# A change to a kernel

A Trainium2 kernel in raw Bass. Each change is traced through the code before it is run; then its result is given, and at the end why.

## The inputs

The reference program's inputs, by name, type and shape:

~~~text
x: float32 [6250, 256]
src: int32 [100000]
dst: int32 [100000]
edge_attr_64: float32 [100000, 64]
L0_gnn_Wq: float32 [256, 256]
L0_gnn_bq: float32 [256]
L0_gnn_Wk: float32 [256, 256]
L0_gnn_bk: float32 [256]
L0_gnn_Wv: float32 [256, 256]
L0_gnn_bv: float32 [256]
L0_gnn_We: float32 [256, 64]
L0_gnn_Wskip: float32 [256, 256]
L0_gnn_bskip: float32 [256]
L0_mix_Wq: float32 [256, 256]
L0_mix_bq: float32 [256]
L0_mix_Wk: float32 [256, 256]
L0_mix_bk: float32 [256]
L0_mix_Wv: float32 [256, 256]
L0_mix_bv: float32 [256]
L0_mix_Wo: float32 [256, 256]
L0_mix_bo: float32 [256]
L0_mix_W1: float32 [256, 1024]
L0_mix_b1: float32 [1024]
L0_mix_W2: float32 [1024, 256]
L0_mix_b2: float32 [256]
L0_mix_ln1_g: float32 [256]
L0_mix_ln1_b: float32 [256]
L0_mix_ln2_g: float32 [256]
L0_mix_ln2_b: float32 [256]
L0_ffn_Wr: float32 [256, 8]
L0_ffn_br: float32 [8]
L0_ffn_W1: float32 [8, 256, 256]
L0_ffn_b1: float32 [8, 256]
L0_ffn_g1: float32 [8, 256]
L0_ffn_be1: float32 [8, 256]
L0_ffn_m1: float32 [8, 256]
L0_ffn_v1: float32 [8, 256]
L0_ffn_W2: float32 [8, 256, 256]
L0_ffn_b2: float32 [8, 256]
L0_ffn_g2: float32 [8, 256]
L0_ffn_be2: float32 [8, 256]
L0_ffn_m2: float32 [8, 256]
L0_ffn_v2: float32 [8, 256]
L0_ffn_Wo: float32 [8, 256, 256]
L0_ffn_bo: float32 [8, 256]
~~~

## The kernel

This version passes the check below. Parts that the changes do not touch are left out, as marked.

~~~python
from contextlib import ExitStack
import numpy as np
import concourse.bass as bass
from concourse import mybir
# ... lines 5 to 10 stand in the diff
N, E_, D, ED = 6250, 100000, 256, 64
H, C = 8, 32
T = 125
NT, ET = N // T, E_ // T
BN = 2 * T
NB = N // BN
FF = 1024
NX = 8
LN_EPS, BN_EPS, Z_EPS, S_EPS = 1e-5, 1e-3, 1e-6, 1e-16
EP, E2 = ET // 2, 2 * T
SB = 18
STEPS = NB * SB
SU = 6
SI = STEPS // SU
assert STEPS >= EP + NT - 1 and SB % SU == 0
RK, R, RA, RP = 6, 6, 3, 6
CH = 16
CE = E_ // CH
CT = ET // CH
# ... lines 30 to 35 stand in the diff
KV = 128 + H // 2
CUTS = (slice(0, 112), slice(112, T))
WALK = STEPS + LAGQ + SU
BIG = 1.0e30
SCALE = float(C) ** -0.5
# ... lines 41 to 44 left out
def wait(eng, sem, value):
    if isinstance(value, int) and value <= 0:
        return
    eng.wait_ge(sem, value)
class Order:
    def __init__(self, eng, sem):
        self.eng, self.sem, self.n = eng, sem, 0
# ... lines 52 to 58 left out
def build(nc, a, out):
    ctx = ExitStack()
    with ctx:
        def sb(name, shape, dt=F32):
            return ctx.enter_context(nc.sbuf_tensor(name, shape, dt))
        def sem(name):
            return ctx.enter_context(nc.semaphore(name))
        def dram(name, shape, dt=F32):
            return nc.dram_tensor(name, shape, dt).ap()
# ... lines 68 to 73 stand in the diff
        early = ExitStack()
        with early:
            weights = early.enter_context(nc.sbuf_tensor("weights", [128, 12288], F32))
            region_r = early.enter_context(nc.sbuf_tensor("region_r", [128, ET * (RW + 2) + ROWS], F32))
# ... lines 78 to 80 left out
        sb("rows_tail", [128, ET * (RW + 2) + ROWS - 12288])
        parts_x = sb("parts_x", [128, 2, 2, 2, BN], F32R)
        parts_h = sb("parts_h", [128, 4, 2, 2, BN], F32R)
        sb("region_s_tail", [128, 11240 - 12 * 2 * BN])
        rec = region_r[0:T, 0:ET * RW].rearrange("p (e m) -> p e m", m=RW)
        src_t = region_r[0:T, ET * RW:ET * (RW + 1)].bitcast(I32)
        dst_t = region_r[0:T, ET * (RW + 1):ET * (RW + 2)].bitcast(I32)
        rows = region_r[0:T, ET * (RW + 2):ET * (RW + 2) + ROWS]
        cols = sb("cols", [128, COLS])
        bns = sb("bns", [128, 2, 2, 16])
        ident = sb("ident", [128, 128])
# ... lines 92 to 94 left out
        idx = sb("idx", [T, RK, 2], I32)
        kv_more = sb("kv_more", [128, 2, 2, 2 * D])
        part = sb("part", [T, 3, 2 * H])
        node = sb("node", [T, 1])
        node_i = sb("node_i", [T, 1], I32)
        walk_i = sb("walk_i", [SI, 3, SU], I32)
        walk_s = sb("walk_s", [SI, 6, SU])
        kvbd = sb("kvbd", [128, 2, KV])
# ... lines 103 to 106 left out
        fence = weights[0:H, 12014:12014 + 10 * CH].rearrange("p (k c) -> p k c", k=10)
# ... lines 108 to 110 left out
        wcat = weights[:, 0:2048].rearrange("p (c n) -> p c n", c=2)
        wmkv = weights[:, 2048:3072].rearrange("p (c n) -> p c n", c=2)
# ... lines 113 to 116 left out
        wmq = weights[:, 3072:3584].rearrange("p (c n) -> p c n", c=2)
        wmo = weights[:, 3584:4096].rearrange("p (c n) -> p c n", c=2)
        wm1 = weights[:, 4096:6144].rearrange("p (c n) -> p c n", c=2)
        wm2 = weights[:, 6144:8192].rearrange("p (c n) -> p c n", c=8)
        wx = [weights[:, 4096 * i:4096 * (i + 1)].rearrange("p (e c n) -> p e c n", e=NX, c=2) for i in range(3)]
        assert 3 * 4096 <= ET * (RW + 2) + R_BR
# ... lines 123 to 125 left out
        def carve(start, *shape, parts=128):
            size = int(np.prod(shape))
            if start is not None:
                used[0] = start
            at = used[0]
            used[0] += size
            assert used[0] <= 11240, used
            flat = region_s[0:parts, at:at + size]
            if len(shape) == 1:
                return flat
            names = "abcd"[:len(shape)]
            return flat.rearrange(f"p ({' '.join(names)}) -> p {' '.join(names)}",
                                  **{n: s for n, s in zip(names[:-1], shape[:-1])})
        skip_row = rows[:, R_GNN:R_GNN + D]
        x_all = region_x[0:T, 0:NT * D].rearrange("p (t d) -> p t d", t=NT)
        xstat = weights[0:T, 12014:12014 + 4 * NT].rearrange("p (t k) -> p t k", t=NT)
        xsix = weights[0:T, 12014 + 4 * NT:12014 + 4 * NT + 60].rearrange("p (t k) -> p t k", t=10)
        xn = carve(0, 2, D, parts=T)
        xnt = carve(None, 2, 2, T)
        kv = carve(None, 2, 2 * D, parts=T)
        xnb = carve(None, 2, D, parts=T)
        skp = carve(None, 2, D, parts=T)
        kt = carve(None, 2, D, parts=T)
        krelu = carve(None, 2, D, parts=T)
        kexp = carve(None, 2, D, parts=T)
# ... lines 151 to 156 stand in the diff
        mq, mqe, mqp = (carve(None, 2, BN) for _ in range(3))
        mat = carve(None, 2, BN)
        mx1 = carve(None, 2, D, parts=T)
        mx1t = carve(None, 2, BN)
        mh = carve(None, 8, BN)
        my = carve(None, 2, 2, D, parts=T)
        mout = rows[:, R_MKV:R_BO].rearrange("p (t d) -> p t d", t=2)
        mx2 = carve(None, 2, D, parts=T)
        rec_tail = rec[:, :, :].rearrange("p e m -> p (e m)")[:, ET * H:ET * RW]
        mxn = rec_tail[:, 0:4 * D].rearrange("p (u t d) -> p u t d", u=2, t=2)
        matn = rec_tail[:, 4 * D:6 * D].rearrange("p (t d) -> p t d", t=2)
        mden = rec_tail[:, 6 * D:6 * D + 4 * H].rearrange("p (o t h) -> p o t h", o=2, t=2)
        assert used[0] <= 8200
# ... lines 170 to 176 stand in the diff
        q_all = x_all
        tail = weights[:, 8192:12288]
        kg_a = tail[:, 0:3 * 4 * D].rearrange("p (r w d) -> p r w d", r=3, w=2)
        kg_b = region_r[:, ET * (RW + 2):ET * (RW + 2) + 4 * D].rearrange("p (w d) -> p w d", w=2)
        kg = [kg_a[:, r] for r in range(3)] + [kg_b] + [kv_more[:, r] for r in range(2)]
        att_b = weights[0:ED, 0:RP * E2].rearrange("p (r t) -> p r t", r=RP)
        hott = tail[0:T, 3072:3072 + RA * E2].rearrange("p (r n) -> p r n", r=RA)
        scores = rec[:, :, :].rearrange("p e m -> p (e m)")[:, 0:ET * H]
# ... lines 185 to 188 left out
        sc_d = [weights[:, 0:CUT].bitcast(I32), weights[:, 8192:8192 + CE - CUT + 1].bitcast(I32)]
        acc = region_x[0:T, :].rearrange("p (t f) -> p t f", t=NT)
        vg = carve(0, R, 2, D)
        pv = carve(None, R, 2, D + H + 1, parts=T)
        hot = carve(None, RA, 2, T, parts=T)
        assert used[0] <= 8200
        fres = carve(12 * 2 * BN, 2, 2, D, parts=T)
        fgn = fxn = carve(None, 2, D, parts=T)
        fx2 = carve(None, 2, 2, D, parts=T)
        fxh, fxl = (parts_x[:, i] for i in range(2))
        fh = carve(None, 2, 2, BN)
        fh1h, fh1l, fh2h, fh2l = (parts_h[:, i] for i in range(4))
        fw = carve(None, 2, 2, NX, parts=T)
        fwt = carve(None, 2, BN, parts=NX)
        fyb = carve(None, 2, 2, D, parts=T)
        psum = ctx.enter_context(nc.psum_tensor("psum", [128, 8, 512], F32))
# ... lines 205 to 216 left out
        m_q, m_exp, m_phi = sem("m_q"), sem("m_exp"), sem("m_phi")
        m_nd, m_an, m_att, m_at, m_o, m_x1 = sem("m_nd"), sem("m_an"), sem("m_att"), sem("m_at"), sem("m_o"), sem("m_x1")
        m_t, m_tc, m_h, m_hr, m_y, m_outr = sem("m_t"), sem("m_tc"), sem("m_h"), sem("m_hr"), sem("m_y"), sem("m_outr")
        m_stored, m_y_read, m_res_in = sem("m_stored"), sem("m_y_read"), sem("m_res_in")
# ... lines 221 to 227 stand in the diff
        turned, turned_out = sem("turned"), sem("turned_out")
        dst_in, mask_ready = sem("dst_in"), sem("mask_ready")
        fence_out, fence_in = sem("fence_out"), sem("fence_in")
        ends_ready, carry_ready, shifted, exped, back, back_out = (
# ... lines 232 to 250 left out
        def node_rows(t_expr, k=1):
            return bass.ds(t_expr * T, k * T)
        def tile_pair(ref, place):
            return ref[:, bass.ds(place, 2, CH), :]
        def before(b, e, d):
            if e >= d:
                return b, e - d
            return None if isinstance(b, int) and b == 0 else (b - 1, e - d + NX)
        def store_mix(eng, b):
            eng.wait_ge(m_outr, b + 1)
            eng.dma_start(res_d[bass.ds(b * BN, BN), :].rearrange("(t p) d -> p t d", p=T), mout[:, :, :]).then_inc(m_stored, 16)
        def twice(eng, n, body, order=()):
            body(0, 0)
            body(1, 1)
            for o in order:
                o.reset()
            with eng.Fori(1, n // 2) as it:
                body(it * 2, 0)
                body(it * 2 + 1, 1)
                for o in order:
                    o.reset()
            if n % 2:
                body(n - 1, 0)
                for o in order:
                    o.reset()
        @block.sync
        def _(sp):
# ... lines 278 to 281 left out
            sp.dma_start(ident[:, :], a["ident"]).then_inc(c_a, 16)
            sp.dma_start(wcat, a["w_gnn"].rearrange("(c p) n -> p c n", p=128)).then_inc(c_a, 16)
            sp.dma_start(wmkv, a["w_mkv"].rearrange("(c p) n -> p c n", p=128)).then_inc(c_a, 16)
            sp.dma_start(rows[:, :], a["rows"]).then_inc(c_a, 16)
            sp.dma_start(cols[:, :], a["cols"]).then_inc(c_a, 16)
            sp.dma_start(blockm[:, :], a["blockm"]).then_inc(c_a, 16)
# ... lines 288 to 293 stand in the diff
            sp.dma_start(walk[0:1, 1, LAGQ:LAGQ + STEPS], walk_d[1:2, :]).then_inc(walk_in, 16)
            sp.dma_start(walk[0:1, 2, LAGP:LAGP + STEPS], walk_d[2:3, :]).then_inc(walk_in, 16)
            with nc.allow_non_contiguous_dma(reason="one row to every partition"):
                sp.dma_start(jb_all, jb_d.rearrange("i s -> (i s)").partition_broadcast(T)).then_inc(walk_in, 16)
            def store_rows(tab, t, rows_of, u):
                for cut in CUTS:
                    sp.dma_start(tab[bass.ds(t * T + cut.start, cut.stop - cut.start), :], rows_of[cut]).then_inc(a_stored[u], 16)
# ... lines 301 to 308 left out
            twice(sp, NT, store_a)
            sp.wait_ge(mkv_done, NT)
            for to, n in ((kg_a.rearrange("p r w d -> p (r w d)"), 12), (kg_b.rearrange("p w d -> p (w d)"), 4),
                          (kv_more.rearrange("p r w d -> p (r w d)"), 8)):
                sp.dma_start(to[T:128], a["x"][0:3 * n, :].rearrange("(p r) d -> p (r d)", p=3)).then_inc(pad_in, 16)
# ... lines 314 to 324 left out
            def load_mix(b, u):
                wait(sp, m_x1, b - 1)
                sp.dma_start(mxt[:, u], xnt_d[:, :, bass.ds(b * BN, BN)].rearrange("c p n -> p c n")).then_inc(m_in[u], 16)
            def load_xn(b, u):
                wait(sp, m_x1, b - 1)
                for cut in CUTS:
                    sp.dma_start(mxn[cut, u], xn_d[bass.ds(b * BN, BN), :].rearrange("(t p) d -> p t d", p=T)[cut]).then_inc(m_xn_in[u], 16)
            def load_skip(b):
# ... lines 333 to 345 stand in the diff
                             kg[s % RK][:, :, D:2 * D]).then_inc(ve_stored[s % RK], 16)
            load_mix(0, 0)
# ... lines 348 to 372 stand in the diff
                sp.wait_ge(ve_stored[r], 16 * (STEPS // RK))
            dst_flat = a["dst"].rearrange("(c n) -> c n", c=CH)
            with nc.allow_non_contiguous_dma(reason="replicates dst over the heads"):
                for c in range(CH):
                    for piece, cut in zip(sc_d, (slice(0, CUT), slice(CUT - 1, CE))):
                        sp.dma_start(piece[c * H:(c + 1) * H, :],
                                     dst_flat[c:c + 1, cut].broadcast_to((H, cut.stop - cut.start))).then_inc(dst_in, 16)
                store_mix(sp, NB - 2)
                load_skip(NB - 1)
                store_mix(sp, NB - 1)
                sp.wait_ge(mask_ready, 1)
                sp.wait_ge(m_stored, 16 * NB)
# ... lines 385 to 387 left out
                sp.dma_start(fence[:, 0:4, :], fence_d.rearrange("k (c h) -> h k c", h=H)).then_inc(fence_in, 16)
                sp.wait_ge(carry_ready, 1)
                sp.dma_start(fence_d[0:2, :].rearrange("k (c h) -> h k c", h=H), fence[:, 8:10, :]).then_inc(fence_out, 16)
# ... lines 391 to 396 left out
            def d_body(it):
                for s in range(SU):
                    k = it * SU + s
                    wait(sp, pv_ready, k - R + 1)
                    sp.dma_start(vg[:, s], ve_d[bass.ds(k, 1)].rearrange("o p w d -> p (o w) d")).then_inc(v_in[s], 16)
# ... lines 402 to 404 left out
            sp.wait_ge(acc_done, STEPS)
            def load_res(b, u):
                if not (isinstance(b, int) and b < 2):
                    sp.wait_ge(f_xn, b - 1)
                sp.dma_start(fres[:, u], res_d[bass.ds(b * BN, BN), :].rearrange("(t p) d -> p t d", p=T)).then_inc(f_in[u], 16)
            def store_out(b, u):
                sp.wait_ge(f_outr, b + 1)
                sp.dma_start(out[bass.ds(b * BN, BN), :].rearrange("(t p) d -> p t d", p=T), fyb[:, u]).then_inc(f_stored[u], 16)
# ... lines 413 to 419 left out
            with sp.Fori(1, (NB - 2) // 2) as it:
                e_body(it * 2, 0)
                e_body(it * 2 + 1, 1)
            e_body(NB - 3, 0)
            store_out(NB - 2, 1)
            store_out(NB - 1, 0)
            sp.wait_ge(f_stored[0], 16 * ((NB + 1) // 2))
            sp.wait_ge(f_stored[1], 16 * (NB // 2))
        @block.gpsimd
        def _(pool):
            pool.dma_start(wz[:, :], a["dst_last"].broadcast_to((SI, EP))).then_inc(last_in, 16)
            nc.gpsimd.iota(wi[:, :], [[T, EP]], base=0, channel_multiplier=0).then_inc(walk_steps, 1)
# ... lines 432 to 437 stand in the diff
            def a_body(t, u):
                pool.wait_ge(xn_ready, t + 1)
                if not (isinstance(t, int) and t < 2):
                    pool.wait_ge(a_stored[u], (t - u) * 56)
                nc.gpsimd.tensor_tensor(xnb[:, u, :], xn[:, u, :], rows[:, R_BO:R_BO + D], ALU.add)
                x_t = x_all[:, bass.ds(t, 1), :].rearrange("p o d -> p (o d)")
                nc.gpsimd.tensor_tensor(x_t, x_t, skip_row, ALU.add).then_inc(xnb_ready, 1)
            twice(pool, NT, a_body)
            for u in range(2):
                pool.wait_ge(a_stored[u], 16 * 7 * (NT // 2))
            def b_body(b):
                for s in range(SB):
                    k, r = b * SB + s, s % RK
                    pool.wait_ge(idx_ready, k + 1)
                    wait(pool, ve_stored[r], (b * (SB // RK) + s // RK) * 16)
                    pool.sem_inc(gather_go, 1)
                    for w in range(2):
                        nc.gpsimd.indirect_dma_start(
                            kg[r][0:T, w, :], None, kv_tab, bass.IndirectOffsetOnAxis(idx[:, r, w:w + 1], 0)
                        ).then_inc(gathered[r], 16)
            b_body(0)
            with pool.Fori(1, NB) as b:
                b_body(b)
# ... lines 461 to 463 left out
        def _(pe):
            mm, tr = nc.tensor.matmul, nc.tensor.transpose
            pe.wait_ge(c_a, CONST_A)
            pe.wait_ge(zero_ready, 1)
            for c in range(2):
                mm(psum[:, 6 + c, 0:129], zero[:, 0:128], zero[:, :], start=True, stop=False)
            def mm3(to, lhs, rhs, start, stop):
                mm(to, lhs[0], rhs[0], start=start, stop=False)
                mm(to, lhs[0], rhs[1], start=False, stop=False)
                return mm(to, lhs[1], rhs[0], start=False, stop=stop)
            def turn(t, u):
                pe.wait_ge(xn_ready, t + 1)
                wait(pe, xnt_ready, t - 1)
                for c in range(2):
                    last = tr(psum[:, u, c * T:(c + 1) * T], xn[:, u, c * 128:(c + 1) * 128], ident[0:T, 0:T])
                last.then_inc(xn_turned, 1)
            def state(t, u):
                pe.wait_ge(kphi_ready, t + 1)
                for c in range(2):
                    last = mm(psum[:, 6 + c, 0:129], kphi[:, u, c * 128:(c + 1) * 128], vone[:, u, c, :],
                              start=False, stop=False)
                last.then_inc(state_done, 1)
            def a_body(t, u, first=False, last_tile=False):
                pe.wait_ge(xnt_low, t + 1)
                for half, (read, done) in enumerate(((sq_read, sq_done), (gnn_out, kv_done))):
# ... lines 489 to 495 left out
                    if half == 1 and not last_tile:
                        turn(t + 1, 1 - u)
# ... lines 498 to 506 left out
            turn(0, 0)
# ... lines 508 to 515 left out
            for c in range(2):
                last = mm(psum[:, 6 + c, 0:129], zero[:, 0:128], zero[:, :], start=False, stop=True)
            last.then_inc(state_done, 1)
            pe.wait_ge(c_b, CONST_B)
            pe.wait_ge(state_ready, 1)
            def eproj(k, s, turn_of):
                pe.wait_ge(att_in[s % RP], turn_of * 16)
                wait(pe, kv_added, k - 1)
# ... lines 524 to 529 stand in the diff
                wait(pe, mult_done, k - 1)
                for w in range(2):
                    last = mm(psum[0:T, 2 + s % 2, w * D:(w + 1) * D], hott[:, s % RA, w * T:(w + 1) * T],
                              q_all[:, bass.ds(j, 1), :].rearrange("p o d -> p (o d)"), start=True, stop=True)
                last.then_inc(q_done, 1)
            def mix(b, u, g):
                kind = g[0]
                if kind == "q":
# ... lines 538 to 544 stand in the diff
                    if o == 1:
                        last.then_inc(m_q, 1)
                elif kind == "attend":
# ... lines 548 to 561 stand in the diff
                    if t == 0:
                        pe.wait_ge(m_at, b + 1)
                    for c in range(2):
                        last = mm(psum[0:T, 7, t * D:(t + 1) * D], mat[:, c, t * T:(t + 1) * T], wmo[:, c, :],
                                  start=(c == 0), stop=(c == 1))
                    if t == 1:
                        last.then_inc(m_o, 1)
                elif kind == "turn1":
# ... lines 570 to 576 stand in the diff
                    pair, o = n // 2, n % 2
                    if n == 0:
                        pe.wait_ge(m_tc, b + 1)
                    if n == 2:
                        wait(pe, m_y_read, b)
                    if o == 0 and pair >= 2:
                        pe.wait_ge(m_hr, b * 4 + pair - 1)
                    for c in range(2):
                        last = mm(psum[:, 5 + pair % 2, o * BN:(o + 1) * BN], wm1[:, c, n * 128:(n + 1) * 128], mx1t[:, c, :],
                                  start=(c == 0), stop=(c == 1))
                    if o == 1:
                        last.then_inc(m_h, 1)
                elif kind == "down":
                    if g[1] == 0:
                        pe.wait_ge(m_hr, b * 4 + 4)
                    for i in range(g[1], g[2]):
                        t, n = i // 8, i % 8
                        last = mm(psum[0:T, 6, t * D:(t + 1) * D], mh[:, n, t * T:(t + 1) * T], wm2[:, n, :],
                                  start=(n == 0), stop=(n == 7))
                    if g[2] == 16:
# ... lines 597 to 603 stand in the diff
            def b_body(b, u):
                for s in range(SB):
                    k = b * SB + s
                    if s % SU == 0:
                        pe.load(regs, walk[0:1, 1, bass.ds(k, SU)])
# ... lines 609 to 614 stand in the diff
                        mix(b, u, mix_at[s])
            twice(pe, NB, b_body)
            pe.load(regs, walk[0:1, 1, STEPS:STEPS + SU])
# ... lines 618 to 623 stand in the diff
            for bt in range(CT):
                wait(pe, turned_out, bt - 3)
                tr(psum[:, bt % 4, 0:T], scores[:, bt * 128:(bt + 1) * 128], ident[0:T, 0:T]).then_inc(turned, 1)
            pe.wait_ge(exped, 1)
            for bt in range(CT):
# ... lines 629 to 631 left out
                tr(psum[0:T, bt % 4, 0:128], sc_a[:, bt * T:(bt + 1) * T], ident[:, :]).then_inc(back, 1)
            def sums(k, s):
# ... lines 634 to 637 left out
                for w in range(2):
                    last = mm(bank, hot[:, s % RA, w, :], pv[:, s, w, 0:PV], start=(w == 0), stop=(w == 1))
# ... lines 640 to 647 left out
            pe.wait_ge(acc_done, STEPS)
            def prelude(b, u):
                pe.wait_ge(f_xn, b + 1)
                wait(pe, f_tc, b)
                for t in range(2):
                    for c in range(2):
                        last = tr(psum[:, 6, c * BN + t * T:c * BN + (t + 1) * T], fxn[:, t, c * 128:(c + 1) * 128], ident[0:T, 0:T])
                last.then_inc(f_t, 1)
            def split_weights(b, e, i):
                if isinstance(b, int) and b == 0:
# ... lines 658 to 726 left out
            with pe.Fori(1, NB // 2) as it:
                e_body(it * 2, 0)
                e_body(it * 2 + 1, 1)
            e_body(NB - 1, 0, last_block=True)
            layer2(NB - 1, NX - 1)
            layer3(NB - 1, NX - 2)
            layer3(NB - 1, NX - 1)
        @block.scalar
        def _(act):
            copy, fn = nc.scalar.copy, nc.scalar.activation
            order = Order(act, act_o)
            def a_body(t, u):
                act.wait_ge(xn_turned, t + 1)
                wait(act, mkv_done, t - 1)
                if not (isinstance(t, int) and t < 2):
                    act.wait_ge(a_stored[u], (t - u) * 56)
                copy(xnt[:, u].rearrange("p c n -> p (c n)"), psum[:, u, 0:2 * T])
                copy(xnt_h[:, u].rearrange("p c n -> p (c n)"), psum[:, u, 0:2 * T]).then_inc(xnt_ready, 1)
                if not (isinstance(t, int) and t == 0):
                    phi_k(t - 1, 1 - u)
            def phi_k(t, u):
                act.wait_ge(kt_ready, t + 1)
                wait(act, kphi_ready, t - 1)
                fn(krelu[:, u, :], kt[:, u, :], ACT.Relu)
                fn(kexp[:, u, :], kt[:, u, :], ACT.Exp).then_inc(kexp_ready, 1)
            act.wait_ge(c_a, CONST_A)
            for half in range(2):
                cut = slice(half * 512, (half + 1) * 512)
                copy(wcat_p[0][:, :, cut], wcat[:, :, cut]).then_inc(wa_up, 1)
            copy(wmkv_p[0], wmkv).then_inc(wa_up, 1)
            twice(act, NT, a_body)
# ... lines 758 to 762 left out
            act.wait_ge(jneg_ready, 1)
            act.wait_ge(c_b, CONST_B)
            regs = [act.alloc_register(f"act_pair{s}") for s in range(SU)]
            def start_edges(k, s, reg):
# ... lines 767 to 776 stand in the diff
                    act.wait_ge(m_q, b + 1)
                    for c in range(2):
                        fn(mq[:, c, :], psum[:, 7, c * BN:(c + 1) * BN], ACT.Relu, bias=cols[:, C_BQ + c:C_BQ + c + 1])
                        last = fn(mqe[:, c, :], psum[:, 7, c * BN:(c + 1) * BN], ACT.Exp, bias=cols[:, C_BQ + c:C_BQ + c + 1])
# ... lines 781 to 791 stand in the diff
                    pair = g
                    act.wait_ge(m_h, b * 4 + pair + 1)
                    for o in range(2):
                        n = 2 * pair + o
# ... lines 796 to 809 stand in the diff
                        mix(b - 1, late_at[s])
                    if s == 14 and not (isinstance(b, int) and b < 2):
                        store_mix(act, b - 2)
            twice(act, NB, b_body, (order,))
            for g in late_at.values():
                mix(NB - 1, g)
            order.reset()
            act.wait_ge(score_done, STEPS)
            for bt in range(CT):
                act.wait_ge(turned, bt + 1)
                copy(sc_a[:, bt * T:(bt + 1) * T], psum[:, bt % 4, 0:T]).then_inc(turned_out, 1)
            act.wait_ge(shifted, 1)
            fn(sc_a, sc_a, ACT.Exp, scale=SCALE).then_inc(exped, 1)
            sview = rec[:, :, :].rearrange("p (b c) m -> p b c m", c=CH)
            for bt in range(CT):
                act.wait_ge(back, bt + 1)
                copy(sview[:, bt, :, 0:H], psum[0:T, bt % 4, 0:128].rearrange("p (c h) -> p c h", c=CH)).then_inc(back_out, 1)
            act.wait_ge(back_out, CT)
            act.wait_ge(rec_ready, 1)
            def d_body(it):
                act.load(regs, walk[0:1, 2, bass.ds(it * SU + LAGP, SU)])
                for s in range(SU):
                    k = it * SU + s
                    place = act.snap(regs[s], min_val=0, max_val=ET - CH - 1)
                    wait(act, sum_done, k - R + 1)
                    copy(pv[:, s, :, D:D + H + 1], tile_pair(rec, place)[:, :, 0:H + 1]).then_inc(meta_ready, 1)
# ... lines 836 to 838 left out
            act.wait_ge(acc_done, STEPS)
            def turned_x(b, u):
                act.wait_ge(f_t, b + 1)
                if not (isinstance(b, int) and b < 2):
                    act.wait_ge(f_lg, b)
                    act.wait_ge(f_h1, (b - 1) * NX)
                copy(fxh[:, u].rearrange("p c n -> p (c n)"), psum[:, 6, 0:2 * BN]).then_inc(f_xh, 1)
            def upper_weights(e):
                for i in range(3):
                    copy(wxh[i][:, e].rearrange("p c n -> p (c n)"), wx[i][:, e].rearrange("p c n -> p (c n)")).then_inc(f_wh, 1)
            def relu(done, used, low, ready, bk, to, layer, b, e):
# ... lines 850 to 852 left out
                for o in range(2):
                    col = e * 2 + o
                    last = fn(fh[:, layer, o, :], psum[:, bk + e % 2, o * BN:(o + 1) * BN], ACT.Relu,
                              bias=bns[:, layer, 1, col:col + 1], scale=bns[:, layer, 0, col:col + 1])
                order(last)
                wait(act, used, n - 1)
                copy(to[:, e % 2].rearrange("p c n -> p (c n)"), fh[:, layer].rearrange("p c n -> p (c n)")).then_inc(ready, 1)
            def e_body(b, u, last_block=False):
                for e in range(NX):
# ... lines 862 to 864 left out
                    if e == 0:
                        act.wait_ge(f_sm, b + 1)
                        fn(fsm[:, u, 0:16], fsm[:, u, 0:16], ACT.Exp).then_inc(f_ex, 1)
                    if before(b, e, 1):
                        relu(f_h2, f_y, f_r2, f_r2h, 2, fh2h, 1, *before(b, e, 1))
                    if e == 1:
                        act.wait_ge(f_wt, b + 1)
                        copy(fwt[:, u, :], psum[0:NX, 7, 256:256 + BN]).then_inc(f_wtc, 1)
# ... lines 873 to 875 left out
            copy(wr_h[:, :, :], wr[:, :, :]).then_inc(f_wh, 1)
# ... lines 877 to 890 left out
        def _(dve):
            tt, ts, stt = nc.vector.tensor_tensor, nc.vector.tensor_scalar, nc.vector.scalar_tensor_tensor
# ... lines 893 to 916 left out
            def norm_apply(x, to):
                for t in range(2):
                    i = ts(to[:, t, :], x[:, t, :], stats[:, t, 6:7], stats[:, t, 8:9], ALU.subtract, ALU.mult)
                return i
            def norm2(x, to):
                norm_stats(x)
                rsqrt(var, LN_EPS, root, scratch)
                return norm_apply(x, to)
# ... lines 925 to 933 left out
            for s in range(SU):
                order(ts(wl, wf, walk_s[:, 0, s:s + 1], 0.0, ALU.is_lt, ALU.add, accum_out=walk_s[:, 1, s:s + 1]))
            order(ts(walk_s[:, 2, :], walk_s[:, 1, :], float(EP - 1), float(T), ALU.min, ALU.mult))
            order(tt(walk_s[:, 3, :], walk_s[:, 0, :], walk_s[:, 2, :], ALU.subtract))
            order(ts(walk_s[:, 1, :], walk_s[:, 1, :], float(EP - 1), None, ALU.min))
            order(nc.vector.tensor_copy(walk_i[:, 0, :], walk_s[:, 1, :]))
            order(tt(walk_s[:, 4, :], walk_k[:, SU:2 * SU], walk_s[:, 1, :], ALU.subtract))
            order(ts(walk_s[:, 4, :], walk_s[:, 4, :], float(NT - 1), None, ALU.min))
            order(nc.vector.tensor_copy(walk_i[:, 1, :], walk_s[:, 4, :]))
            order(nc.vector.memset(walk_s[:, 5, :], 0.0))
            for c in range(1, CH):
                order(stt(walk_s[:, 5, :], walk_s[:, 1, :], float(CT // 2 * c), walk_s[:, 5, :], ALU.is_ge, ALU.add))
            order(ts(walk_s[:, 4, :], walk_s[:, 1, :], float(2 * CH), None, ALU.mult))
# ... lines 947 to 952 stand in the diff
                wait(dve, xnb_ready, t - 1)
                one, st = bass.ds(t, 1), xstat[:, bass.ds(t, 1), :].rearrange("p o k -> p (o k)")
                ts(xn[:, u, :], x_all[:, one, :].rearrange("p o d -> p (o d)"), st[:, 0:1], st[:, 2:3],
# ... lines 956 to 963 left out
            def tables(t, u, last_tile):
                dve.wait_ge(sq_done, t + 1)
                dve.wait_ge(xnb_ready, t + 1)
                if not (isinstance(t, int) and t < 2):
                    dve.wait_ge(a_stored[u], (t - u) * 56)
                x_t = x_all[:, bass.ds(t, 1), :].rearrange("p o d -> p (o d)")
# ... lines 970 to 980 left out
            def a_body(t, u, last_tile=False):
                if not last_tile:
                    ln(t + 1, 1 - u)
                if not (isinstance(t, int) and t == 0):
# ... lines 985 to 1012 left out
                a_body(it * 2 + 1, 1)
                order.reset()
            a_body(NT - 2, 0)
# ... lines 1016 to 1021 stand in the diff
                last = ts(kvbd[:, c, 128:KV], blockm[:, ::C], ksum[:, c:c + 1], None, ALU.mult)
            last.then_inc(state_ready, 1)
            order.reset()
            dve.wait_ge(walk_in, 64)
            ts(jneg, jb_all, -1.0, node[:, 0:1], ALU.mult, ALU.subtract).then_inc(jneg_ready, 1)
            order(nc.vector.memset(scores, 0.0))
            order.reset()
            regs = [dve.alloc_register(f"dve_walk{s}") for s in range(SU)]
            score_rows = scores.rearrange("p (e h) -> p e h", h=H)
            def add_edges(k, s, turn_of):
                dve.wait_ge(gathered[s % RK], turn_of * 32)
# ... lines 1033 to 1041 left out
            def total(k, s):
                dve.wait_ge(mult_done, k + 1)
                wait(dve, score_done, k - 2)
                nc.vector.tensor_reduce(part[:, s % 3, :].rearrange("p (w h) -> p w h", w=2),
                                        kg[s % RK][0:T, :, 0:D].rearrange("p w (h c) -> p w h c", c=C),
                                        AX, ALU.add).then_inc(red_done, 1)
            def keep(k, s, reg):
                to = tile_pair(score_rows, dve.snap(reg, min_val=0, max_val=ET - CH - 1))
                dve.wait_ge(red_done, k + 1)
                wait(dve, score_done, k)
                tt(to, to, part[:, s % 3, :].rearrange("p (w h) -> p w h", w=2), ALU.add).then_inc(score_done, 1)
            def mix(b, u, g):
                if g == "phi":
                    dve.wait_ge(m_exp, b + 1)
                    stt(mqp, mqe, 1.0, mq, ALU.min, ALU.add).then_inc(m_phi, 1)
# ... lines 1057 to 1070 stand in the diff
                    dve.wait_ge(m_o, b + 1)
                    dve.wait_ge(m_xn_in[u], (b // 2 + 1) * 32 if isinstance(b, int) else (b - u) * 16 + 32)
                    order(tt(my[:, u], psum[0:T, 7, :].rearrange("p (t d) -> p t d", t=2), mxn[:, u], ALU.add))
                elif g == "stats1":
                    norm_stats(my[:, u])
                elif g == "norm1":
                    signal(norm_apply(my[:, u], mx1), m_x1, b + 1)
                elif g == "gain1":
                    order(tt(my[:, u], mx1, row2(R_G1), ALU.mult))
# ... lines 1080 to 1099 left out
            mix_at = {0: "phi", 3: "attend", 8: "sum1", 9: "stats1", 10: "root", 11: "root2", 12: "norm1", 13: "gain1"}
            late_at = {15: "sum2", 16: "stats2", 17: "root"}
            last_at = {1: "root2", 4: "norm2", 5: "gain2", 6: "add2"}
            def b_body(b, u):
                for s in range(SB):
                    k = b * SB + s
                    if s % SU == 0:
                        dve.load(regs, walk[0:1, 2, bass.ds(k, SU)])
                    if s in last_at and not (isinstance(b, int) and b < 2):
                        mix(b - 2, u, last_at[s])
                    if s in late_at and not (isinstance(b, int) and b == 0):
# ... lines 1111 to 1127 left out
            for layer in range(2):
                col = [cols[:, C_FF + (layer * 5 + i) * 16:C_FF + (layer * 5 + i + 1) * 16] for i in range(5)]
                b_, g_, be_, m_, v_ = col
                scale, bias = bns[:, layer, 0, :], bns[:, layer, 1, :]
# ... lines 1132 to 1135 left out
                tt(bias, bias, be_, ALU.add).then_inc(bn_ready, 1)
# ... lines 1137 to 1155 left out
            nc.vector.tensor_copy(by_place[:, :, :, H], dst_t[:, :].rearrange("p (c b) -> p c b", c=CH)).then_inc(rec_ready, 1)
            dve.wait_ge(m_stored, 16 * NB)
# ... lines 1158 to 1184 left out
            def add(k, s, reg):
# ... lines 1186 to 1188 left out
                to = acc[:, bass.ds(j, 1), :].rearrange("p o f -> p (o f)")
                tt(to, to, psum[0:T, 4 + s % 2, 0:PV], ALU.add).then_inc(acc_done, 1)
            def d_body(it):
                dve.load(regs, walk[0:1, 1, bass.ds(it * SU + LAGQ - LAG, SU)])
                for s in range(SU):
                    k = it * SU + s
                    dve.wait_ge(meta_ready, k + 1)
                    wait(dve, sum_done, k - RA + 1)
                    stt(hot[:, s % RA], iota[:, :].unsqueeze(1).broadcast_to((T, 2, T)), jb_all[:, bass.ds(k, 1)],
                        pv[:, s, :, D + H:D + H + 1].broadcast_to((T, 2, T)), ALU.add, ALU.is_equal).then_inc(hot_ready, 1)
                    dve.wait_ge(v_in[s], it * 16 + 16)
                    tt(pv[:, s, :, 0:D].rearrange("p w (h c) -> p w h c", h=H), vg[0:T, s].rearrange("p w (h c) -> p w h c", h=H),
                       pv[:, s, :, D:PV].unsqueeze(3).broadcast_to((T, 2, H, C)), ALU.mult).then_inc(pv_ready, 1)
# ... lines 1202 to 1209 left out
            dve.wait_ge(acc_done, STEPS)
            def residual(b, u):
                dve.wait_ge(f_in[u], (b // 2 + 1) * 16 if isinstance(b, int) else (b - u) * 8 + 16)
                wait(dve, f_t, b)
                both = acc[:, bass.ds(b * 2, 2), :]
# ... lines 1215 to 1217 left out
                for t in range(2):
                    one = acc[:, bass.ds(b * 2 + t, 1), :].rearrange("p o f -> p (o f)")
# ... lines 1220 to 1235 left out
            def lower(upper_ready, ready, used, up, low, layer, b, e):
# ... lines 1237 to 1239 left out
                tt(low[:, e % 2].rearrange("p c n -> p (c n)"), fh[:, layer].rearrange("p c n -> p (c n)"),
                   up[:, e % 2].rearrange("p c n -> p (c n)").bitcast(F32), ALU.subtract).then_inc(ready, 1)
# ... lines 1242 to 1320 left out
def kernel(**inputs):
# ... lines 1322 to 1332 left out
    row = np.concatenate([gnn("bskip"), gnn("bq"), gnn("bk"), gnn("bv"), mix("bk"), mix("bv"), mix("bo"), mix("b2"),
                          mix("ln1_g"), mix("ln1_b"), mix("ln2_g"), mix("ln2_b"), ffn("br")])
    dst = g["dst"].astype(np.int32, copy=False)
# ... lines 1336 to 1367 left out
~~~

## The check

Each version is built for the chip and then run in the instruction-level simulator with its race detector on. The run must end, and the outputs must be finite and agree with the reference within bounds. A version can fail by a data race, a semaphore race, a deadlock, NaN or inf, wrong values, a read of memory that it has not written, or a refusal by the build. The simulator fills memory that was never written with NaN and refuses most reads of bytes that still belong to an earlier tile.

## Change 1, to the kernel above

~~~diff
--- before.py
+++ after.py
@@ -5,6 +5,7 @@
 F32 = mybir.dt.float32
 I32 = mybir.dt.int32
 F32R = mybir.dt.float32r
+BF16 = mybir.dt.bfloat16
 ALU = mybir.AluOpType
 ACT = mybir.ActivationFunctionType
 AX = mybir.AxisListType.X
@@ -30,6 +31,7 @@
 RW = H + 2
 PV = D + H
 LAGQ = 5
+LAGS = 2
 LAGP = 2
 LAGV = 6
 LAG = 2
@@ -68,6 +70,7 @@
         kv_tab, ve_d = dram("kv_tab", (N, 2 * D)), dram("ve_d", (STEPS, 128, 2, D))
         xn_d, xnt_d = dram("xn_d", (N, D)), dram("xnt_d", (2, 128, N))
         skip_d, res_d = dram("skip_d", (N, D)), dram("res_d", (N, D))
+        ab_d = dram("ab_d", (2, E_), BF16)
         walk_d, jb_d = dram("walk_d", (3, STEPS), I32), dram("jb_d", (SI, SU))
         fence_d = dram("fence_d", (4, 128))
         region_x = sb("region_x", [128, NT * PV])
@@ -151,6 +154,9 @@
         kphi = carve(None, 2, D, parts=T)
         vone = carve(None, 2, 2, 129, parts=T)
         zero = carve(None, 129)
+        dst_c = carve(None, ET, parts=T).bitcast(I32)
+        dst_p = carve(None, ET, parts=T).bitcast(I32)
+        dst_ab = carve(None, ET, parts=T).bitcast(BF16).rearrange("p (h n) -> p h n", h=2)
         assert used[0] <= 8200
         mxt = carve(0, 2, 2, BN)
         mres = carve(None, 2, D, parts=T)
@@ -170,7 +176,8 @@
         wf, wl = region_s[0:SI, 8200:8200 + EP], region_s[0:SI, 8600:8600 + EP]
         wz, wi = region_s[0:SI, 9000:9000 + EP].bitcast(I32), region_s[0:SI, 9400:9400 + EP].bitcast(I32)
         walk_k = sb("walk_k", [SI, 2 * SU], I32)
-        dstb = carve(8200, RA, E2).bitcast(I32)
+        ab_b = carve(8200, RP * E2 // 2, parts=2).bitcast(BF16).rearrange("p (r n) -> p r n", r=RP)
+        coef = weights[0:2, 1600:1600 + 64].bitcast(BF16)[:, 0:T]
         jb_all = carve(None, STEPS, parts=T)
         jneg = carve(None, STEPS, parts=T)
         walk = carve(None, 3, WALK, parts=1).bitcast(I32)
@@ -221,7 +228,8 @@
         gather_go = sem("gather_go")
         gathered = [sem(f"gathered{r}") for r in range(RK)]
         att_in = [sem(f"att_in{r}") for r in range(RP)]
-        dstb_in = [sem(f"dstb_in{r}") for r in range(RA)]
+        ab_in = [sem(f"ab_in{r}") for r in range(RP)]
+        dst_c_in, ab_ready, ab_out, dst_spread = sem("dst_c_in"), sem("ab_ready"), sem("ab_out"), sem("dst_spread")
         jneg_ready = sem("jneg_ready")
         e_done, idx_ready, kv_added, hott_ready, q_done, mult_done, red_done, score_done = (
             sem("e_done"), sem("idx_ready"), sem("kv_added"), sem("hott_ready"), sem("q_done"), sem("mult_done"), sem("red_done"), sem("score_done"))
@@ -288,6 +296,8 @@
             sp.wait_ge(walk_ready, 1)
             sp.dma_start(walk_d.rearrange("w (i s) -> i w s", s=SU), walk_i[:, :, :]).then_inc(walk_out, 16)
             sp.dma_start(jb_d, walk_s[:, 3, :]).then_inc(walk_out, 16)
+            sp.wait_ge(ab_ready, 1)
+            sp.dma_start(ab_d.rearrange("h (p n) -> p h n", p=T), dst_ab).then_inc(ab_out, 16)
             sp.wait_ge(walk_clear, 1)
             sp.wait_ge(walk_out, 32)
             sp.dma_start(walk[0:1, 0, 0:STEPS], walk_d[0:1, :]).then_inc(walk_in, 16)
@@ -333,13 +343,9 @@
                 wait(sp, m_outr, b)
                 for cut in CUTS:
                     sp.dma_start(mres[cut, :, :], skip_d[bass.ds(b * BN, BN), :].rearrange("(t p) d -> p t d", p=T)[cut]).then_inc(m_res_in, 16)
-            dst_all = a["dst"]
             sp.wait_ge(walk_in, 64)
+            sp.wait_ge(ab_out, 16)
             regs = [sp.alloc_register(f"sp_pair{s}") for s in range(SU)]
-            def load_dst(k, ra, reg):
-                i = sp.snap(reg, min_val=0, max_val=EP - 1)
-                wait(sp, hott_ready, k - RA + 1)
-                sp.dma_start(dstb[:, ra, :], dst_all[bass.ds(i * E2, E2)].partition_broadcast(128)).then_inc(dstb_in[ra], 16)
             def store_ve(k, s):
                 sp.wait_ge(kv_added, k + 1)
                 sp.dma_start(ve_d[bass.ds(k, 1)].rearrange("o p w d -> p (o w) d"),
@@ -348,25 +354,25 @@
             sp.wait_ge(pad_in, 48)
             def b_body(b, u):
                 for s in range(SB):
-                    k, ra = b * SB + s, s % RA
+                    k = b * SB + s
                     if s % SU == 0:
                         sp.load(regs, walk[0:1, 0, bass.ds(k, SU)])
                     if s >= LAGV or not (isinstance(b, int) and b == 0):
                         store_ve(k - LAGV, (s - LAGV) % SB)
-                    i = sp.snap(regs[s % SU], min_val=0, max_val=EP - 1)
+                    first_edge = sp.snap(sp.snap(regs[s % SU], min_val=0, max_val=EP - 1) * E2, min_val=0, max_val=(EP - 1) * E2)
+                    wait(sp, dst_spread, k - RP + 1)
+                    sp.dma_start(ab_b[:, s % RP, :], ab_d[:, bass.ds(first_edge, E2)]).then_inc(ab_in[s % RP], 16)
                     wait(sp, e_done, k - RP + 1)
-                    sp.dma_start(att_b[:, s % RP, :], a["attr_t"][:, bass.ds(i * E2, E2)]).then_inc(att_in[s % RP], 16)
-                    load_dst(k, ra, regs[s % SU])
+                    sp.dma_start(att_b[:, s % RP, :], a["attr_t"][:, bass.ds(first_edge, E2)]).then_inc(att_in[s % RP], 16)
                     if s == 1 and not (isinstance(b, int) and b < 2):
                         load_skip(b - 2)
                     if s == 5:
                         load_xn(b, u)
                     if s == 8 and not (isinstance(b, int) and b == NB - 1):
                         load_mix(b + 1, 1 - u)
-            with nc.allow_non_contiguous_dma(reason="one row to every partition"):
-                twice(sp, NB, b_body)
-                for s in range(LAGV):
-                    store_ve(STEPS - LAGV + s, SB - LAGV + s)
+            twice(sp, NB, b_body)
+            for s in range(LAGV):
+                store_ve(STEPS - LAGV + s, SB - LAGV + s)
             load_skip(NB - 2)
             sp.wait_ge(score_done, STEPS)
             for r in range(RK):
@@ -432,6 +438,7 @@
             nc.gpsimd.iota(walk_k[:, 0:SU], [[T, SU]], base=0, channel_multiplier=T * SU).then_inc(walk_steps, 1)
             nc.gpsimd.iota(walk_k[:, SU:2 * SU], [[1, SU]], base=0, channel_multiplier=SU).then_inc(walk_steps, 1)
             nc.gpsimd.iota(node_i[:, :], [[0, 1]], base=0, channel_multiplier=1).then_inc(walk_steps, 1)
+            pool.dma_start(dst_c, a["dst"].rearrange("(p n) -> p n", p=T)).then_inc(dst_c_in, 16)
             pool.dma_start(src_t[:, :], a["src_t"]).then_inc(c_walk, 16)
             pool.dma_start(dst_t[:, :], a["dst_t"]).then_inc(c_walk, 16)
             pool.wait_ge(skip_row_ready, 1)
@@ -524,6 +531,10 @@
                 for w in range(2):
                     last = mm(psum[0:T, s % 2, w * D:(w + 1) * D], att_b[:, s % RP, w * T:(w + 1) * T], we[:, :], start=True, stop=True)
                 last.then_inc(e_done, 1)
+            def spread(k, s, turn_of):
+                pe.wait_ge(ab_in[s % RP], turn_of * 16)
+                wait(pe, hott_ready, k - 1)
+                mm(psum[0:T, 4, (s % 2) * E2:(s % 2 + 1) * E2], coef, ab_b[:, s % RP, :], start=True, stop=True).then_inc(dst_spread, 1)
             def qprod(k, s, reg):
                 j = pe.snap(reg, min_val=0, max_val=NT - 1)
                 pe.wait_ge(hott_ready, k + 1)
@@ -538,7 +549,7 @@
                     o = g[1]
                     if o == 0:
                         pe.wait_ge(m_in[u], (b // 2 + 1) * 16 if isinstance(b, int) else (b - u) * 8 + 16)
-                        wait(pe, m_x1, b)
+                        wait(pe, m_tc, b)
                     for c in range(2):
                         last = mm(psum[:, 7, o * BN:(o + 1) * BN], wmq[:, c, o * 128:(o + 1) * 128], mxt[:, u, c, :],
                                   start=(c == 0), stop=(c == 1))
@@ -548,14 +559,16 @@
                     pe.wait_ge(m_phi, b + 1)
                     for t in range(2):
                         for c in range(2):
-                            last = mm(psum[0:T, 4 + 3 * t, c * KV:(c + 1) * KV], mqp[:, c, t * T:(t + 1) * T], kvbd[:, c, :],
-                                      start=True, stop=True)
+                            mm(psum[0:T, 7, t * D + c * 128:t * D + (c + 1) * 128], mqp[:, c, t * T:(t + 1) * T], kvbd[:, c, 0:128],
+                               start=True, stop=True)
+                            last = mm(psum[0:T, 4 + t, 2 * BN + c * H // 2:2 * BN + (c + 1) * H // 2], mqp[:, c, t * T:(t + 1) * T],
+                                      kvbd[:, c, 128:KV], start=True, stop=True)
                     last.then_inc(m_nd, 1)
                 elif kind == "turn":
                     pe.wait_ge(m_an, b + 1)
                     for t in range(2):
                         for c in range(2):
-                            last = tr(psum[:, 4, c * BN + t * T:c * BN + (t + 1) * T], matn[:, t, c * 128:(c + 1) * 128], ident[0:T, 0:T])
+                            last = tr(psum[:, 7, c * BN + t * T:c * BN + (t + 1) * T], matn[:, t, c * 128:(c + 1) * 128], ident[0:T, 0:T])
                     last.then_inc(m_att, 1)
                 elif kind == "out":
                     t = g[1]
@@ -570,7 +583,7 @@
                     pe.wait_ge(m_x1, b + 1)
                     for t in range(2):
                         for c in range(2):
-                            last = tr(psum[:, 4, c * BN + t * T:c * BN + (t + 1) * T], mx1[:, t, c * 128:(c + 1) * 128], ident[0:T, 0:T])
+                            last = tr(psum[:, 7, c * BN + t * T:c * BN + (t + 1) * T], mx1[:, t, c * 128:(c + 1) * 128], ident[0:T, 0:T])
                     last.then_inc(m_t, 1)
                 elif kind == "up":
                     n = g[1]
@@ -597,7 +610,7 @@
                         last.then_inc(m_y, 1)
             pe.wait_ge(walk_in, 64)
             regs = [pe.alloc_register(f"pe_tile{s}") for s in range(SU)]
-            mix_at = {0: ("q", 0), 1: ("q", 1), 7: ("attend",), 10: ("turn",), 11: ("out", 0), 12: ("out", 1)}
+            mix_at = {2: ("q", 0), 3: ("q", 1), 7: ("attend",), 10: ("turn",), 11: ("out", 0), 12: ("out", 1)}
             late_at = {1: ("turn1",), 4: ("up", 0), 5: ("up", 1), 6: ("up", 2), 7: ("up", 3), 8: ("up", 4), 9: ("up", 5),
                        10: ("up", 6), 11: ("up", 7), 13: ("down", 0, 2), 14: ("down", 2, 5), 15: ("down", 5, 9),
                        16: ("down", 9, 13), 17: ("down", 13, 16)}
@@ -609,6 +622,8 @@
                     if s >= LAGQ or not (isinstance(b, int) and b == 0):
                         eproj(k - LAGQ, (s - LAGQ) % SB, b * (SB // RP) + (s - LAGQ) // RP + 1)
                         qprod(k - LAGQ, (s - LAGQ) % SB, regs[s % SU])
+                    if s >= LAGS or not (isinstance(b, int) and b == 0):
+                        spread(k - LAGS, (s - LAGS) % SB, b * (SB // RP) + (s - LAGS) // RP + 1)
                     if s in late_at and not (isinstance(b, int) and b == 0):
                         mix(b - 1, 1 - u, late_at[s])
                     if s in mix_at:
@@ -618,6 +633,8 @@
             for s in range(LAGQ):
                 eproj(STEPS - LAGQ + s, SB - LAGQ + s, (STEPS - LAGQ + s) // RP + 1)
                 qprod(STEPS - LAGQ + s, SB - LAGQ + s, regs[s])
+                if s < LAGS:
+                    spread(STEPS - LAGS + s, SB - LAGS + s, (STEPS - LAGS + s) // RP + 1)
             for g in late_at.values():
                 mix(NB - 1, 0, g)
             pe.wait_ge(score_done, STEPS)
@@ -767,10 +784,10 @@
                 i = act.snap(reg, min_val=0, max_val=EP - 1)
                 wait(act, red_done, k - RK + 1)
                 copy(idx[:, s % RK, :], src_t[:, bass.ds(i * 2, 2)]).then_inc(idx_ready, 1)
-            def one_hot(k, s, turn_of):
-                act.wait_ge(dstb_in[s % RA], turn_of * 16)
+            def one_hot(k, s):
+                act.wait_ge(dst_spread, k + 1)
                 wait(act, q_done, k - RA + 1)
-                order(fn(hott[:, s % RA, :], dstb[0:T, s % RA, :], ACT.Abs, bias=jneg[:, bass.ds(k, 1)]))
+                order(fn(hott[:, s % RA, :], psum[0:T, 4, (s % 2) * E2:(s % 2 + 1) * E2], ACT.Abs, bias=jneg[:, bass.ds(k, 1)]))
                 fn(hott[:, s % RA, :], hott[:, s % RA, :], ACT.Relu, bias=1.0, scale=-1.0).then_inc(hott_ready, 1)
             def mix(b, g):
                 if g == "phi":
@@ -781,11 +798,11 @@
                     last.then_inc(m_exp, 1)
                 elif g == "turn":
                     act.wait_ge(m_att, b + 1)
-                    copy(mat[:, :, :].rearrange("p c n -> p (c n)"), psum[:, 4, 0:2 * BN]).then_inc(m_at, 1)
+                    copy(mat[:, :, :].rearrange("p c n -> p (c n)"), psum[:, 7, 0:2 * BN]).then_inc(m_at, 1)
                 elif g == "turn1":
                     act.wait_ge(m_t, b + 1)
                     for c in range(2):
-                        last = fn(mx1t[:, c, :], psum[:, 4, c * BN:(c + 1) * BN], ACT.Identity,
+                        last = fn(mx1t[:, c, :], psum[:, 7, c * BN:(c + 1) * BN], ACT.Identity,
                                   scale=cols[:, C_G1 + c:C_G1 + c + 1], bias=cols[:, C_E1 + c:C_E1 + c + 1])
                     last.then_inc(m_tc, 1)
                 else:
@@ -796,14 +813,14 @@
                         last = fn(mh[:, n, :], psum[:, 5 + pair % 2, o * BN:(o + 1) * BN], ACT.Relu,
                                   bias=cols[:, C_B1 + n:C_B1 + n + 1])
                     last.then_inc(m_hr, 1)
-            mix_at, late_at = {0: "phi", 8: "turn"}, {0: "turn1", 4: 0, 6: 1, 8: 2, 10: 3}
+            mix_at, late_at = {1: "phi", 8: "turn", 17: "turn1"}, {4: 0, 6: 1, 8: 2, 10: 3}
             def b_body(b, u):
                 for s in range(SB):
                     k = b * SB + s
                     if s % SU == 0:
                         act.load(regs, walk[0:1, 0, bass.ds(k, SU)])
                     start_edges(k, s, regs[s % SU])
-                    one_hot(k, s, b * (SB // RA) + s // RA + 1)
+                    one_hot(k, s)
                     if s in mix_at:
                         mix(b, mix_at[s])
                     if s in late_at and not (isinstance(b, int) and b == 0):
@@ -947,6 +964,11 @@
             order(stt(walk_s[:, 4, :], walk_s[:, 5, :], float(1 - CT * CH), walk_s[:, 4, :], ALU.mult, ALU.add))
             nc.vector.tensor_copy(walk_i[:, 2, :], walk_s[:, 4, :]).then_inc(walk_ready, 1)
             nc.vector.memset(walk.rearrange("p w n -> p (w n)"), 0).then_inc(walk_clear, 1)
+            dve.wait_ge(dst_c_in, 16)
+            order(ts(dst_p, dst_c, 7, None, ALU.logical_shift_right))
+            order(nc.vector.tensor_copy(dst_ab[:, 0, :], dst_p))
+            order(ts(dst_p, dst_c, 127, None, ALU.bitwise_and))
+            nc.vector.tensor_copy(dst_ab[:, 1, :], dst_p).then_inc(ab_ready, 1)
             order.reset()
             def ln(t, u):
                 wait(dve, xn_turned, t - 1)
@@ -1016,6 +1038,8 @@
             a_body(NT - 1, 1, last_tile=True)
             phi_k(NT - 1, 1)
             dve.wait_ge(state_done, NT + 1)
+            order(nc.vector.memset(coef, 1.0))
+            order(nc.vector.memset(coef[0:1, :], 128.0))
             for c in range(2):
                 order(nc.vector.tensor_copy(ksum[:, c:c + 1], psum[:, 6 + c, 128:129]))
                 tt(kvbd[:, c, 0:128], psum[:, 6 + c, 0:128], blockm[:, :], ALU.mult)
@@ -1057,14 +1081,13 @@
                 elif g == "attend":
                     dve.wait_ge(m_nd, b + 1)
                     den = mden.rearrange("p o t h -> p (o t h)")
-                    both = [psum[0:T, 4 + 3 * t, 0:2 * KV].rearrange("p (c n) -> p c n", c=2) for t in range(2)]
                     for t in range(2):
-                        i = ts(mden[:, 0, t].rearrange("p (c h) -> p c h", c=2), both[t][:, :, 128:KV], Z_EPS, None, ALU.add)
+                        i = ts(mden[:, 0, t], psum[0:T, 4 + t, 2 * BN:2 * BN + H], Z_EPS, None, ALU.add)
                     order(i)
                     order(nc.vector.reciprocal(den[:, 2 * H:4 * H], den[:, 0:2 * H]))
                     for t in range(2):
                         i = tt(matn[:, t, :].rearrange("p (c h d) -> p c h d", c=2, d=C),
-                               both[t][:, :, 0:128].rearrange("p c (h d) -> p c h d", d=C),
+                               psum[0:T, 7, t * D:(t + 1) * D].rearrange("p (c h d) -> p c h d", c=2, d=C),
                                mden[:, 1, t, :].rearrange("p (c h) -> p c h", c=2).unsqueeze(3).broadcast_to((T, 2, H // 2, C)), ALU.mult)
                     i.then_inc(m_an, 1)
                 elif g == "sum1":
~~~

### Trace

1. Hunks in order.
   - BF16 and `LAGS = 2`; DRAM `ab_d` (2, E_) in bf16.
   - `dst_c`, `dst_p` and `dst_ab` carved after `zero`. `dstb` becomes `ab_b` at 8200 on 2 partitions; `coef` sits in weights columns 1600:1664.
   - Semaphores `ab_in[6]`, `dst_c_in`, `ab_ready`, `ab_out`, `dst_spread` replace `dstb_in`.
   - SP stores `ab_d` and loads `ab_b` slots; `load_dst` goes. Pool loads `dst_c`.
   - PE gains `spread` into bank 4 halves. `q` moves to steps 2 and 3, waiting on `m_tc`. `attend` numerators move to bank 7, denominators to banks 4 and 5, columns 500:508. `turn` and `turn1` move to bank 7.
   - ACT `one_hot` reads bank 4; `phi` moves to step 1 and `turn1` to step 17 of its own block.
   - DVE computes the dst split, memsets `coef`, and reads the new attend places.

2. Space. xn 512, xnt 500, then kv 1024, xnb, skp, kt, krelu, kexp 512 each: 4596. kphi 512, vone 516, zero 129: 5753. Three of 800: 8153, under 8200. `ab_b` takes 6·250/2 = 750, exactly the old 3·250, so `jb_all` does not move.

3. Values. dst < 6250, so dst>>7 ≤ 48 and dst&127 ≤ 127, both exact in bf16. `coef` row 0 is 128 and row 1 is 1, so the product is dst, summed in fp32. `dst_ab` is 800 words, hence 2×800 bf16; the "(p n)" layouts with p=125, n=800 agree on load and store. The shift and mask run on int32 views, where raw bits are exact. Each `order(...)` precedes the reuse of `dst_p`.

4. Do the new buffers meet live data? `dst_ab` (7353:8153) overlaps `my` and `mx2`, and `dst_c` overlaps `mh`. SP waits `ab_out` 16 before `load_mix(0, 0)`; `q` needs `m_in`, and those buffers are written downstream of it. `coef` overlaps `wcat`, but its memsets follow `dve.wait_ge(state_done, NT + 1)`, after the tile products, and precede `state_ready`, which PE awaits. It lies above `att_b` (0:1500). Other users of columns 1600:1664 in left-out lines cannot be judged.

5. `ab_b` ring. SP at k waits `dst_spread` ≥ k-5, so spread k-6 has completed, the last reader of slot k%6. `spread` waits turn_of·16: k=0 gives 16; in block 1 at s=0, (0-2)//6 = -1 gives 1·3-1+1 = 3 turns, which is right for k=16 (third use of slot 4). The final pair uses (STEPS-2+s)//6+1. Counts agree.

6. Deadlock? PE step k+2 runs eproj(k-3), qprod(k-3), then spread(k). qprod needs one_hot(k-3); spread(k) needs `hott_ready` ≥ k-1, hence one_hot(k-2). ACT one_hot(k) needs spread(k) and q_done ≥ k-2, both from that PE step. No cycle.
   ACT step 17 blocks on `m_t`, which PE gives at step 19. Before that PE needs spread(17), eproj(14), qprod(14) (hott 15), and `m_x1` from DVE step 12. ACT's own one_hot(17) precedes its `turn1`, so the tail qprod(STEPS-1) is also fed.
   q at PE steps 2 and 3 awaits `m_tc` b, given by ACT's previous step 17. ACT step 1 `phi` gets `m_q` from PE step 3, where spread(1) comes first. Closed as far as printed; the body of DVE's step loop is left out.

7. Bank 7 reuse. Attend waits `m_phi`, after ACT read q. `turn` waits `m_an`, after DVE read the numerators. `out` waits `m_at`. `turn1` waits `m_x1`, after sum1. q waits `m_tc`. Every reader has finished with the whole bank before the next write.

8. Bank 4. Can PE write while ACT reads? `spread` waits `wait(pe, hott_ready, k - 1)`, so only one_hot(k-2) is known finished. Take k=3: it writes columns 250:500 after `hott_ready` ≥ 2, while one_hot(2) may be reading columns 0:250 with `ACT.Abs`. k=4 repeats this with the halves exchanged. Bytes are disjoint, but bank and partitions 0-124 are the same. qprod(k-3) in that PE step needs only one_hot(k-3), and `ab_in` is six deep, so nothing else orders the pair. The Trainium skill (PSUM) states that a TensorE write and a ScalarE read of one bank × quadrant at once collide even at disjoint columns, and that hardware does not stall.

9. Denominators widen the exposure. DVE attend reads bank 4 columns 500:508 after `m_nd`; PE spread and ACT one_hot continue in bank 4 without any wait on `m_an` until PE step 10. In bank 5, attend(b) at PE step 7 writes den while ACT may still be reading up pair 0 of b-1; the `m_hr` wait for that pair comes only at up 4, step 8. Up 4 then writes bank 5 while DVE may read den. Again columns are disjoint, banks shared.

10. Did the earlier layout share banks? There, `up` pairs alternated banks 5 and 6 with `m_hr` waits, eproj and qprod alternated whole banks, and the 125-column transposes used four banks. The printed unchanged sites keep concurrent engines in separate banks; bank 4 now departs from that. `start=True` clearing in bank 4 harms no sum, since these groups complete in one matmul.

11. Weighing. Values, rings, space and progress close by the lines above. The first fault met is the unordered PE write of spread(k) against ACT's read for k-1 in bank 4, from the first trips onward; the bank 5 sharing comes later. By byte address everything is ordered, so a detector that looked only at addresses would let it through, which leaves real doubt. The forecast is a data race in the form of a PSUM bank conflict.

Verdict before the run: it fails with a data race (chance of passing: 42 in 100).

### Result

The version failed with a data race.

~~~text
PsumBankConflict: PSUM bank conflict (core 0): Activation READ(psum) and the earlier PE WRITE(psum) both use PSUM bank 4, partitions 0-31, and nothing orders them: the earlier instruction is PE instruction #1108 and engine Activation is only synchronized with PE instructions through #1105.
Prior Instruction I-2645 :  PE Matmult wait:S[ab_in1]>=16 out=[dt.float32@psum_set+2298:[[4096, 125], [1, 250]]] in=[dt.bfloat16@region_s_set+16650:[[22480, 2], [1, 250]], dt.bfloat16@weights_set+3200:[[24576, 2], [1, 125]]] start_tensor_calc=True stop_tensor_calc=True tile_size=(32, 128) tile_position=(0, 0)  update:S[dst_spread]++1
Current Instruction I-7086 : ACT Activation wait:S[dst_spread]>=1 out=[dt.float32@weights_set+11264:[[12288, 125], [1, 250]]] in=[dt.float32@psum_set+2048:[[4096, 125], [1, 250]], dt.float32@region_s_set+9400:[[11240, 125], [1, 1]], 1, 0] func=ActivationFunctionType.Abs  update:S[act_order]++1
~~~

## Trying a fix

Steps 8 and 9 found this fault. PE #1108 is `spread(1)`, writing bank 4 columns 250:500 while ACT's I-7086, `one_hot(0)`, reads columns 0:250. `hott_ready` must therefore reach k. The step 9 denominators need one exclusive place: bank 5, between ACT's pair 0 read and `up` 4.

~~~diff
--- before.py
+++ after.py
@@ -534,5 +534,5 @@
             def spread(k, s, turn_of):
                 pe.wait_ge(ab_in[s % RP], turn_of * 16)
-                wait(pe, hott_ready, k - 1)
+                wait(pe, hott_ready, k)
                 mm(psum[0:T, 4, (s % 2) * E2:(s % 2 + 1) * E2], coef, ab_b[:, s % RP, :], start=True, stop=True).then_inc(dst_spread, 1)
             def qprod(k, s, reg):
@@ -558,9 +558,10 @@
                 elif kind == "attend":
                     pe.wait_ge(m_phi, b + 1)
+                    wait(pe, m_hr, b * 4 - 3)
                     for t in range(2):
                         for c in range(2):
                             mm(psum[0:T, 7, t * D + c * 128:t * D + (c + 1) * 128], mqp[:, c, t * T:(t + 1) * T], kvbd[:, c, 0:128],
                                start=True, stop=True)
-                            last = mm(psum[0:T, 4 + t, 2 * BN + c * H // 2:2 * BN + (c + 1) * H // 2], mqp[:, c, t * T:(t + 1) * T],
+                            last = mm(psum[0:T, 5, t * H + c * H // 2:t * H + (c + 1) * H // 2], mqp[:, c, t * T:(t + 1) * T],
                                       kvbd[:, c, 128:KV], start=True, stop=True)
                     last.then_inc(m_nd, 1)
@@ -625,4 +626,6 @@
                     if s >= LAGS or not (isinstance(b, int) and b == 0):
                         spread(k - LAGS, (s - LAGS) % SB, b * (SB // RP) + (s - LAGS) // RP + 1)
+                    if s == 8:
+                        pe.wait_ge(m_an, b + 1)
                     if s in late_at and not (isinstance(b, int) and b == 0):
                         mix(b - 1, 1 - u, late_at[s])
@@ -1083,5 +1086,5 @@
                     den = mden.rearrange("p o t h -> p (o t h)")
                     for t in range(2):
-                        i = ts(mden[:, 0, t], psum[0:T, 4 + t, 2 * BN:2 * BN + H], Z_EPS, None, ALU.add)
+                        i = ts(mden[:, 0, t], psum[0:T, 5, t * H:(t + 1) * H], Z_EPS, None, ALU.add)
                     order(i)
                     order(nc.vector.reciprocal(den[:, 2 * H:4 * H], den[:, 0:2 * H]))
~~~

Bank 4 then alternates strictly between `spread` and `one_hot`, and bank 5 holds 16 denominator columns only after pair 0 is read and until `m_an`. `spread(k)` needs `one_hot(k-1)`, which needs only earlier PE steps. The new risk is the `m_an` wait at PE step 8: DVE step 3 likely needs `eproj(3)` and `qprod(3)`, both issued before it, but that loop body is left out. A hidden overlap of `coef` is also possible, so passing is somewhat more likely than not. Chance of passing: 66 in 100.

The patched version passed the check.

The pass confirms that the ordered bank 4 clears the check and that the wait on `m_an` at PE step 8 does not deadlock; the patched version was not run on a chip. The patch cures the fault. It gives up the overlap of `spread(k)` with `one_hot(k-1)`, so the two halves no longer act as a double buffer. The bank 5 hunks were not tested alone. DVE's step 3 and the `coef` overlap were guesses at left-out lines.

## Why change 1 failed

The deciding rule is in the message and in the Trainium skill's PSUM page: order by bank and quadrant, not by address. Before the change `one_hot` read `dstb`, in SBUF, behind `dstb_in`, so ACT had no read in PSUM there that PE could meet. A chip is exposed (not run): the page measures a collision error and wrong reads for a TensorE write against a ScalarE read, even at disjoint columns.

The trace in hindsight. Step 8 alone found the reported pair; the section on the fix also credits step 9, but that step is about the denominators. Step 8's worked case k=3 is sound; the reported case is k=1, where the value of `wait(pe, hott_ready, k - 1)` is 0 and no wait is emitted, within step 11's "from the first trips onward".

The result settles step 11's doubt whether the detector looks only at byte addresses: it reports banks. Step 9's denominator conflicts in banks 4 and 5 are not shown by a run. The printed waits leave them open, though the body of DVE's step loop is left out. The patched version lacks them: the denominators have left bank 4, `attend` waits `m_hr` at b·4-3, pair 0 of block b-1, and PE waits `m_an` at b+1 at step 8, before `up` 4 of block b-1. Steps 4 and 6 left parts open on unprinted lines; the pass shows no fault there.

To carry over. When two different engines among TensorE, ScalarE and VectorE use the same quadrant of one PSUM bank, check that their accesses are ordered, even at disjoint columns. If two column halves of a bank serve as a double buffer, each write must be ordered against the read of the other half too. Test the wait also at the trip where its value falls to zero.
